# A change to a kernel

A Trainium2 kernel in raw Bass. Each change is traced through the code before it is run; then its result is given, and at the end why.

## The inputs

From the reference program:

~~~python
kernel_name = 'mk_cond_seq_d4_seqx_r2_5f41d9'
~~~

The reference program's inputs, by name, type and shape:

~~~text
x: float32 [2, 2048, 512]
cond_2048: float32 [2, 1024]
mask_BxS_ff1: float32 [2, 2048]
mask_BxS_ik0: int32 [2, 2048]
mask_BxSx1_fk1: float32 [2, 2048, 1]
L0_cond_ln_g: float32 [512]
L0_cond_ln_b: float32 [512]
L0_cond_ada_w: float32 [1536, 1024]
L0_cond_ada_b: float32 [1536]
L0_cond_in_proj_w: float32 [2048, 512]
L0_cond_conv_w: float32 [1024, 4]
L0_cond_conv_b: float32 [1024]
L0_cond_x_proj_w: float32 [96, 1024]
L0_cond_dt_proj_w: float32 [1024, 64]
L0_cond_dt_proj_b: float32 [1024]
L0_cond_A_log: float32 [1024, 16]
L0_cond_D_param: float32 [1024]
L0_cond_out_proj_w: float32 [512, 1024]
L1_cond_norm_w: float32 [512]
L1_cond_norm_b: float32 [512]
L1_cond_q_w: float32 [512, 512]
L1_cond_q_b: float32 [512]
L1_cond_k_w: float32 [512, 512]
L1_cond_k_b: float32 [512]
L1_cond_v_w: float32 [512, 512]
L1_cond_v_b: float32 [512]
L1_cond_emb_w: float32 [1024, 1024]
L1_cond_emb_b: float32 [1024]
L1_cond_sb_norm_w: float32 [512]
L1_cond_sb_norm_b: float32 [512]
L1_cond_out_w: float32 [512, 512]
L1_cond_out_b: float32 [512]
L2_cond_norm_scale: float32 [512]
L2_cond_norm_bias: float32 [512]
L2_cond_Wq: float32 [512, 512]
L2_cond_bq: float32 [512]
L2_cond_Wk: float32 [512, 512]
L2_cond_bk: float32 [512]
L2_cond_Wv: float32 [512, 512]
L2_cond_bv: float32 [512]
L2_cond_film_emb_W: float32 [1024, 1024]
L2_cond_film_emb_b: float32 [1024]
L2_cond_film_norm_scale: float32 [512]
L2_cond_film_norm_bias: float32 [512]
L2_cond_film_out_W: float32 [512, 512]
L2_cond_film_out_b: float32 [512]
L3_cond_ln_w: float32 [512]
L3_cond_ln_b: float32 [512]
L3_cond_Wq: float32 [512, 512]
L3_cond_bq: float32 [512]
L3_cond_Wk: float32 [512, 512]
L3_cond_bk: float32 [512]
L3_cond_Wv: float32 [512, 512]
L3_cond_bv: float32 [512]
L3_cond_W_emb: float32 [1024, 1024]
L3_cond_b_emb: float32 [1024]
L3_cond_ln2_w: float32 [512]
L3_cond_ln2_b: float32 [512]
L3_cond_W_out: float32 [512, 512]
L3_cond_b_out: float32 [512]
~~~

## The kernel

This version passes the check below. Parts that the changes do not touch are left out, as marked.

~~~python
from contextlib import ExitStack
import concourse.bass as bass
from concourse import mybir
F32 = mybir.dt.float32
F32R = mybir.dt.float32r
I32 = mybir.dt.int32
ACT = mybir.ActivationFunctionType
ALU = mybir.AluOpType
AX = mybir.AxisListType
P = 128
NB = 2
S = 2048
D = 512
KD = D // P
CH = 512
NC_B = S // CH
# ... lines 17 to 42 left out
    def sb(self, name, shape, dt=F32):
        return self.ctx.enter_context(self.nc.sbuf_tensor(f"{self.stage}_{name}", shape, dt))
# ... lines 45 to 61 left out
def column(cols, name, first=0, count=None):
    at = 0
    for other, width in COLUMNS:
        if other == name:
            return cols[:, at + first:at + (width if count is None else first + count)]
        at += width
# ... lines 68 to 90 left out
def film_pe(nc, pe, f):
    pe.wait_ge(f.loaded, 16)
    silu = f.keep["silu"]
    for half in range(2):
        for k in range(KC):
            mm = nc.tensor.matmul(f.ps_row[half][0:NB, :], silu[:, k, :], f.w[:, k, half * D:(half + 1) * D],
# ... lines 97 to 101 left out
        mm = nc.tensor.transpose(f.ps[:, t, :], f.row[:, t * P:(t + 1) * P], f.keep["ident"][0:NB, 0:NB])
    mm.then_inc(f.made, 1)
def film_dve(nc, dve, f):
# ... lines 105 to 107 left out
    for half in range(2):
        dve.wait_ge(f.row_made, half + 1)
        nc.vector.tensor_copy(f.row[:, half * D:(half + 1) * D], f.ps_row[half][0:NB, :]).then_inc(f.row_copied, 1)
    dve.wait_ge(f.made, 1)
    for part in range(2):
        slot = part if f.layer else 1 - part
        nc.vector.tensor_tensor(f.proj[:, slot, :, :], f.ps[:, part * KD:(part + 1) * KD, :],
                                on_batches(column(cols, bias, part * KD, KD)), ALU.add).then_inc(f.biased, 1)
    dve.wait_ge(f.biased, 2)
    nc.vector.tensor_scalar(f.proj[:, 0, :, :], f.proj[:, 0, :, :], 1.0, None, ALU.add).then_inc(f.folded, 1)
# ... lines 118 to 121 left out
    nc.vector.tensor_tensor(col[:, 1, :, :], col[:, 1, :, :], f.proj[:, 1, :, :], ALU.add).then_inc(f.folded, 1)
    dve.wait_ge(f.folded, 3)
def stage_condition(nc, a, keep):
    with ExitStack() as ctx:
# ... lines 126 to 156 left out
        def _(dve):
# ... lines 158 to 160 left out
            for b in range(NB):
                nc.vector.tensor_tensor(keep["gate"][:, b, :], ps_gate[b][:, :], gate_b[:, :], ALU.add)
# ... lines 163 to 166 left out
def stage_mamba(nc, a, keep, out):
    with ExitStack() as ctx:
# ... lines 169 to 173 left out
        SLOTS = 3
        OUT_STEPS = [1, 4, 8, 11, 15, 18, 22, 25]
# ... lines 176 to 213 left out
        h = r.sb("h", [P, SLOTS, G, CH])
        hc = r.sb("hc", [P, SLOTS, G, CH])
# ... lines 216 to 270 left out
        def _(pool):
# ... lines 272 to 278 left out
            def chunk(b, c, first, more):
                it = b * NC_B + c
                for i in range(CG):
                    ct, g = divmod(i, NG)
                    pool.wait_ge(s["h_done"], it * CG + i + 1)
                    pool.wait_ge(s["sum_mm"], it * CG + max(i - SLOTS + 1, 0))
                    nc.gpsimd.tensor_tensor(hc[:, i % SLOTS, :, :], h[:, i % SLOTS, :, :],
# ... lines 286 to 294 left out
        def _(act):
# ... lines 296 to 301 left out
            for half in range(2):
                nc.scalar.activation(pick[half * BC_ROWS:(half + 1) * BC_ROWS, :], ident[0:BC_ROWS, 0:BC_ROWS],
# ... lines 304 to 309 left out
            def start(b):
                act.wait_ge(s["turned"], b * NC_B * KD)
                for i, v in enumerate((fa, fb)):
# ... lines 313 to 316 left out
            def chunk(b, c, first, more):
# ... lines 318 to 347 left out
                def save_state(i):
                    ct, g = divmod(i, NG)
                    act.wait_ge(s["h_done"], it * CG + i + 1)
                    nc.scalar.activation(state[:, ct, g * G:(g + 1) * G], h[:, i % SLOTS, :, CH - 1], ACT.Copy
# ... lines 352 to 356 left out
                for i in range(CG):
# ... lines 358 to 360 left out
                    if i >= SLOTS:
                        save_state(i - SLOTS)
                    else:
                        act.wait_ge(s["h_done"], it * CG)
                    for j in range(G):
                        n = g * G + j
                        last = nc.scalar.activation(da[i % SLOTS][:, j, :], dt[:, ct % 2, :], ACT.Exp, scale=a_neg[:, ct, n:n + 1])
# ... lines 368 to 378 left out
                for i in range(CG - SLOTS, CG):
# ... lines 380 to 383 left out
        def _(dve):
            def norm_stats(it):
# ... lines 386 to 396 left out
                nc.vector.tensor_scalar(var_eps[:, :], mv[:, :, 1], EPS, None, ALU.add).then_inc(s["var_done"], 1)
                own.end()
            def add_residual(b, it, t):
# ... lines 400 to 404 left out
                nc.vector.tensor_tensor(x_in[:, t, :], bank[t][:, :], x_in[:, t, :], ALU.add).then_inc(s["out_done"], 1)
# ... lines 406 to 417 left out
            def chunk(b, c, first, more):
# ... lines 419 to 421 left out
                for e in range(CT):
# ... lines 423 to 430 left out
                    own.inc(nc.vector.tensor_scalar(conv[:, w, :], x_ext[:, w, 0:CH], conv_w[:, e, 0:1], conv_b[:, e:e + 1],
                                                    ALU.mult, ALU.add))
                    for j in range(1, CONV):
                        own.wait()
                        last = nc.vector.scalar_tensor_tensor(out=conv[:, w, :], in0=x_ext[:, w, j:j + CH],
                                                              scalar=conv_w[:, e, j:j + 1], in1=conv[:, w, :],
                                                              op0=ALU.mult, op1=ALU.add)
# ... lines 438 to 443 left out
                def make_dt(ct):
                    dve.wait_ge(s["soft_done"], it * CT + ct + 1)
                    nc.vector.scalar_tensor_tensor(out=dt[:, ct % 2, :], in0=dt[:, ct % 2, :], scalar=0.0, in1=soft[:, :],
                                                   op0=ALU.max, op1=ALU.add).then_inc(s["dt_done"], 1)
# ... lines 448 to 455 left out
                def drive(i):
# ... lines 457 to 462 left out
                    dve.wait_ge(s["hc_done"], it * CG + max(i - SLOTS + 1, 0))
                    dve.wait_ge(s["state_saved"], it * CG + max(i - SLOTS + 1, 0))
                    own.inc(nc.vector.tensor_tensor(h[:, i % SLOTS, :, :], du[:, :].unsqueeze(1).to_broadcast([P, G, CH]),
                                                    bc[:, g * G:(g + 1) * G, :], ALU.mult))
                def read_y(ct):
                    dve.wait_ge(s["sum_mm"], it * CG + (ct + 1) * NG)
                    nc.vector.scalar_tensor_tensor(out=u[:, ct, :], in0=u[:, ct, :], scalar=d_par[:, ct:ct + 1],
                                                   in1=bank[4 + ct % 2][:, :], op0=ALU.mult, op1=ALU.add
                                                   ).then_inc(s["y_read"], 1)
                drive(0)
                for i in range(CG):
# ... lines 474 to 479 left out
                    for j in range(G):
                        last = nc.vector.tensor_tensor_scan(h[:, i % SLOTS, j, :], da[i % SLOTS][:, j, :], h[:, i % SLOTS, j, :],
                                                            state[:, ct, g * G + j:g * G + j + 1], ALU.mult, ALU.add)
# ... lines 483 to 500 left out
        def _(pe):
# ... lines 502 to 508 left out
            def project_back(it, t, half):
                if t == 0 and half == 0:
                    pe.wait_ge(s["wo_in"], (it + 1) * 16)
                    pe.wait_ge(s["gated"], (it + 1) * CT)
                for k in range(half * CT // 2, (half + 1) * CT // 2):
                    mm = nc.tensor.matmul(bank[t][:, :], zy[:, k, t * P:(t + 1) * P], w_out[:, k, :],
                                          start=(k == 0), stop=(k == CT - 1))
                if half:
# ... lines 517 to 521 left out
            def chunk(b, c, first, more):
# ... lines 523 to 550 left out
                for i in range(CG):
# ... lines 552 to 558 left out
                    for j in range(G):
                        mm = nc.tensor.matmul(bank[4 + ct % 2][:, :], ident[:, :], hc[:, i % SLOTS, j, :],
                                              start=(g == 0 and j == 0), stop=(g == NG - 1 and j == G - 1))
                    mm.then_inc(s["sum_mm"], 1)
                    if i in OUT_STEPS and not first:
                        t, half = divmod(OUT_STEPS.index(i), 2)
                        if t == 0 and half == 0:
                            pe.wait_ge(s["bc_act_done"], (it + 1) * N)
                            pe.wait_ge(s["bc_dve_done"], (it + 1) * N)
                        project_back(it - 1, t, half)
                    if i in Z_STEPS:
# ... lines 570 to 577 left out
                        elif e >= 2:
# ... lines 579 to 611 left out
def norm_dve(nc, dve, m, own, it, src):
# ... lines 613 to 621 left out
    nc.vector.tensor_scalar(m.var_eps[:, :], m.mv[:, :, 1], EPS, None, ALU.add).then_inc(m.var_done, 1)
# ... lines 623 to 644 left out
def take_film(nc, act, m, batch_film, film, b, film_set):
    act.wait_ge(m.turned, b * NC_B * KD)
    for i, v in enumerate(film):
# ... lines 648 to 655 left out
DH1 = D // H1
QT = S // P
NT = NB * QT
def stage_qkv(nc, a, keep, src, parts, mask_parts, v, spare):
    with ExitStack() as ctx:
# ... lines 661 to 721 left out
                        pe.wait_ge(w_in[which], 16)
                    pe.wait_ge(s["full_done"], it * NQ + i - 1) if i >= 2 else pe.wait_ge(s["full_done"], it * NQ)
                    for k in range(KD):
                        mm = nc.tensor.matmul(bank[2 + i % 2][:, :], w[which][:, k, mt * P:(mt + 1) * P], m.xn_t[:, k, :],
                                              start=(k == 0), stop=(k == KD - 1))
                    mm.then_inc(s["qk_mm"], 1)
                if more:
                    norm_pe(nc, pe, m, it + 1)
            with pe.Fori(0, NB) as b:
                each_chunk(pe, b, lambda it: norm_pe(nc, pe, m, it), chunk)
            pe.wait_ge(s["v_biased"], NCH * TT)
            pe.wait_ge(s["full_done"], NCH * NQ)
            for film in films:
                film_pe(nc, pe, film)
        @block.scalar
        def _(act):
            act.dma_start(v_b[:, :], row_on_all(a["L1_cond_v_b"])).then_inc(s["small_in"], 16)
            act.dma_start(mask[:, :], a["mask_ff1_columns"]).then_inc(s["small_in"], 16)
            act.dma_start(mrow[:, :], a["mask_BxS_ff1"].rearrange("b (t j) -> (b t) j", j=P)).then_inc(s["small_in"], 16)
            for i, n in ((2, "v"), (0, "q"), (1, "k")):
                act.dma_start(w[i][:, :, :], a[f"L1_cond_{n}_w"].rearrange("(k p) n -> p k n", p=P)).then_inc(w_in[i], 16)
            act.wait_ge(m.x_loaded, 16)
            for film in films:
                film_load(act, film, a)
            act.wait_ge(s["mask_done"], 1)
            nc.scalar.activation(mrow_parts[:, 0, :], mrow[:, :], ACT.Copy).then_inc(s["mask_done"], 1)
            def norm(it):
                act.wait_ge(s["qk_mm"], it * NQ)
                norm_act(nc, act, m, it, ACT.Identity, lambda k: g[:, k:k + 1], lambda k: bvec[:, k:k + 1])
            with act.Fori(0, NB) as b:
                def chunk(it, c, more):
                    for t in range(TT):
                        act.wait_ge(s["v_biased"], it * TT + t + 1)
                        nc.scalar.activation(v[:, bass.ds(c * TT + t, 1), bass.ds(b * D, D)].rearrange("p a d -> p (a d)"),
                                             vb[:, t % 2, :], ACT.Copy,
                                             scale=mask[:, bass.ds(it * TT + t, 1)]).then_inc(s["v_done"], 1)
                    for i in range(NQ):
                        which, mt = divmod(i, KD)
                        act.wait_ge(s["qk_mm"], it * NQ + i + 1)
                        act.wait_ge(s["second_done"], it * NQ + max(i - 1, 0))
                        nc.scalar.activation(full[:, i % 2, :], bank[2 + i % 2][:, :], ACT.Identity,
                                             bias=qk_bias[which][:, mt:mt + 1]).then_inc(s["full_done"], 1)
                        act.wait_ge(s["full_done"], it * NQ + i + 1)
                        act.wait_ge(stored[i % 2], (it * (NQ // 2) + i // 2) * 16)
                        nc.scalar.activation(pair[:, i % 2, 0, :], full[:, i % 2, :], ACT.Copy).then_inc(s["first_done"], 1)
                    if more:
                        norm(it + 1)
                each_chunk(act, b, norm, chunk)
        @block.vector
        def _(dve):
            dve.wait_ge(s["small_in"], 48)
            nc.vector.tensor_scalar(mrow[:, :], mrow[:, :], 1e6, -1e6, ALU.mult, ALU.add).then_inc(s["mask_done"], 1)
            dve.wait_ge(s["mask_done"], 2)
            nc.vector.tensor_tensor(mrow_parts[:, 1, :], mrow[:, :], mrow_parts[:, 0, :].bitcast(F32), ALU.subtract).then_inc(s["mask_done"], 1)
            def norm(it):
                own = Chain(dve, s["own_dve"], it, DVE_NORM)
                dve.wait_ge(m.x_loaded, (it + 1) * 16)
                norm_dve(nc, dve, m, own, it, lambda t: m.x[:, t, :])
                own.end()
            def chunk(it, c, more):
                for t in range(TT):
                    dve.wait_ge(s["v_mm"], it * TT + t + 1)
                    dve.wait_ge(s["v_done"], it * TT + max(t - 1, 0))
                    nc.vector.tensor_tensor(vb[:, t % 2, :], bank[t % 2][:, :], v_b[:, :], ALU.add).then_inc(s["v_biased"], 1)
                for i in range(NQ):
                    dve.wait_ge(s["first_done"], it * NQ + i + 1)
                    nc.vector.tensor_tensor(pair[:, i % 2, 1, :], full[:, i % 2, :], pair[:, i % 2, 0, :].bitcast(F32),
                                            ALU.subtract).then_inc(s["second_done"], 1)
                    if i == NORM_AT and more:
                        norm(it + 1)
            with dve.Fori(0, NB) as b:
                each_chunk(dve, b, norm, chunk)
            for film in films:
                film_dve(nc, dve, film)
def stage_attention(nc, a, keep, parts, mask_parts, v):
    with ExitStack() as ctx:
        r = Room(nc, ctx, "attn")
        ROWS_MAX, ROWS = 3 * DH1 + 2, 3 * DH1 + 4
        HALF = S // 2
        QB = S // CH
# ... lines 802 to 817 stand in the diff
        m_parts = r.sb("m_parts", [QT, 2, P], F32R)
        v_h = [r.sb(f"v_h{i}", [P, QT, DH1]) for i in range(3)]
        o_raw = r.sb("o_raw", [P, CH])
        o_t = r.sb("o_t", [P, CH])
        rden = r.sb("rden", [P, CH])
        ps_max = [r.ps(f"ps_max{i}", [P, CH]) for i in range(2)]
        ps_s = [r.ps(f"ps_s{i}", [P, HALF]) for i in range(2)]
# ... lines 825 to 831 stand in the diff
        NSTACK = 7
        def each_head(engine, head):
            head(0, 0, 0)
            with engine.Fori(0, (HEADS - 5) // 3) as i:
                for j in range(1, 4):
                    head(3 * i + j, j % 3, i + j // 3)
            for hd in range(HEADS - 4, HEADS):
                head(hd, hd % 3, hd // 3)
        def is_head(hd, which):
            return isinstance(hd, int) and hd == which
        def max_tiles(hd, u):
            ahead, i = (1, (u + LEAD) * PER) if u < TURN_MAX else (2, (u - TURN_MAX) * PER)
            if any(is_head(hd, HEADS - k) for k in range(1, ahead + 1)):
                return []
            return [(ahead, i + j) for j in range(PER)]
        BEFORE = NMAX + 1 + LEAD * PER
        EACH = NMAX + 2
        def bank_items(hd):
            items = []
            for u in range(QT):
                items += [("max", u, t) for t in max_tiles(hd, u)]
                if u == TURN_O and not is_head(hd, 0):
                    items.append(("turn_o", u, None))
                if u == TURN_MAX and not is_head(hd, HEADS - 1):
                    items.append(("turn_max", u, None))
            return items
        def first_item(hd):
            if is_head(hd, 0):
                return BEFORE
            if is_head(hd, HEADS - 1):
                return first_item(HEADS - 2) + len(bank_items(HEADS - 2))
            return hd * EACH + (BEFORE - 1)
        def item_at(hd, kind, u, j=0):
            mine = [n for n, (k, at, _) in enumerate(bank_items(hd)) if (k, at) == (kind, u)]
            parity = (BEFORE if is_head(hd, 0) else BEFORE - 1) % 2
            return first_item(hd) + mine[j], (parity + mine[j]) % 2
        @block.sync
        def _(sp):
            def load_stacks(hd, slot, b):
                f = (hd - b * H1) * DH1
                at = slice(b * S, (b + 1) * S)
                part = lambda which, p: parts[which, p, bass.ds(f, DH1), at]
                sp.dma_start(k_st[slot][0:DH1, :].bitcast(F32), part(1, 0)).then_inc(stack_in[slot], 16)
                sp.dma_start(k_st[slot][DH1:2 * DH1, :].bitcast(F32), part(1, 1)).then_inc(stack_in[slot], 16)
                sp.dma_start(k_st[slot][2 * DH1:3 * DH1, :].bitcast(F32), part(1, 0)).then_inc(stack_in[slot], 16)
                sp.dma_start(k_st[slot][3 * DH1:3 * DH1 + 2, :].bitcast(F32), mask_parts[:, at]).then_inc(stack_in[slot], 16)
                sp.dma_start(q_st[slot][0:DH1, :].bitcast(F32), part(0, 0)).then_inc(stack_in[slot], 16)
                sp.dma_start(q_st[slot][DH1:2 * DH1, :].bitcast(F32), part(0, 0)).then_inc(stack_in[slot], 16)
                sp.dma_start(q_st[slot][2 * DH1:3 * DH1, :].bitcast(F32), part(0, 1)).then_inc(stack_in[slot], 16)
            def max_rows(hd, slot):
                sp.wait_ge(s["m_second"], hd + 1)
                for i in range(2):
                    row = 3 * DH1 + 2 + i
                    sp.dma_start(q_st[slot][row:row + 1, :].bitcast(F32).rearrange("o (q j) -> o q j", j=P),
                                 m_parts[:, i, :].bitcast(F32)).then_inc(s["max_in"], 16)
            def turn(hd, slot, b):
                max_rows(hd, slot)
                sp.wait_ge(s["s_mm"], hd * QT * 2)
                load_stacks(hd + 2, (slot + 2) % 3, b)
            for hd in range(2):
                sp.wait_ge(s["rows_set"], hd + 1)
                load_stacks(hd, hd, 0)
            max_rows(0, 0)
            sp.wait_ge(s["rows_set"], 3)
            load_stacks(2, 2, 0)
            with sp.Fori(0, 4) as i:
                for j in range(3):
                    turn(3 * i + 1 + j, (1 + j) % 3, 0)
            turn(13, 13 % 3, 0)
            for hd in range(14, 17):
                turn(hd, hd % 3, 1)
            with sp.Fori(0, 4) as i:
                for j in range(3):
                    turn(3 * i + 17 + j, (17 + j) % 3, 1)
            turn(29, 29 % 3, 1)
            for hd in range(30, HEADS):
                max_rows(hd, hd % 3)
        @block.gpsimd
        def _(pool):
# ... lines 911 to 926 stand in the diff
        @block.tensor
        def _(pe):
            def max_mm(seq, bank, slot, nth, i):
                if i == 0:
                    pe.wait_ge(stack_in[slot], (nth + 1) * NSTACK * 16)
                if not (isinstance(seq, int) and seq < 2):
                    pe.wait_ge(s["bank_read"], seq - 1)
                qt, kc = divmod(i, QB)
                nc.tensor.matmul(ps_max[bank][:, :], q_st[slot][0:ROWS_MAX, qt * P:(qt + 1) * P],
                                 k_st[slot][0:ROWS_MAX, kc * CH:(kc + 1) * CH], start=True, stop=True).then_inc(s["bank_filled"], 1)
            def turn_max(seq, bank, hd):
                pe.wait_ge(s["m_done"], hd + 1)
                pe.wait_ge(s["bank_read"], seq - 1)
                nc.tensor.transpose(ps_max[bank][0:QT, 0:P], m_all[:, :], keep["ident"][:, :]).then_inc(s["bank_filled"], 1)
            def turn_o(seq, bank, hd):
                pe.wait_ge(s["o_scaled"], hd + 1)
                pe.wait_ge(s["bank_read"], seq - 1)
                for t in range(CH // P):
                    mm = nc.tensor.transpose(ps_max[bank][:, t * P:(t + 1) * P], o_t[:, t * P:(t + 1) * P], keep["ident"][:, :])
                mm.then_inc(s["bank_filled"], 1)
            def score_mm(hd, slot, kt, half):
                if kt == 0 and half == 0:
                    pe.wait_ge(s["max_in"], (hd + 1) * 32)
                if kt or not is_head(hd, 0):
                    pe.wait_ge(s["exp_done"], (hd * QT + kt - 1) * 2 + half + 1)
                for c in range(2):
                    q0 = half * HALF + c * CH
                    mm = nc.tensor.matmul(ps_s[half][:, c * CH:(c + 1) * CH], k_st[slot][0:ROWS, kt * P:(kt + 1) * P],
                                          q_st[slot][0:ROWS, q0:q0 + CH], start=True, stop=True)
                mm.then_inc(s["s_mm"], 1)
            def pv_mm(hd, slot, kt):
                if kt == 0:
                    pe.wait_ge(s["v_copied"], hd + 1)
                    if not is_head(hd, 0):
# ... lines 961 to 977 stand in the diff
                    def take_max(j):
                        if j < len(tiles):
                            ahead, i = tiles[j]
                            max_mm(*item_at(hd, "max", u, j), (slot + ahead) % 3, nth + (slot + ahead) // 3, i)
                    for half in range(2):
                        if u + 1 < QT:
                            score_mm(hd, slot, u + 1, half)
                        elif not is_head(hd, HEADS - 1):
# ... lines 986 to 995 stand in the diff
                        turn_o(*item_at(hd, "turn_o", u), hd - 1)
                    if u == TURN_MAX and not is_head(hd, HEADS - 1):
                        turn_max(*item_at(hd, "turn_max", u), hd + 1)
            for i in range(NMAX):
                max_mm(i, i % 2, 0, 0, i)
            turn_max(NMAX, NMAX % 2, 0)
            for i in range(LEAD * PER):
                max_mm(NMAX + 1 + i, (NMAX + 1 + i) % 2, 1, 0, i)
            for half in range(2):
# ... lines 1005 to 1011 stand in the diff
        def _(act):
            def first_part(seq, bank, hd):
                act.wait_ge(s["bank_filled"], seq + 1)
                if not is_head(hd, 0):
                    act.wait_ge(s["max_in"], hd * 32)
                nc.scalar.activation(m_parts[:, 0, :], ps_max[bank][0:QT, 0:P], ACT.Copy, scale=-1.0).then_inc(s["m_first"], 1)
            def exp(hd, kt, half):
# ... lines 1019 to 1025 stand in the diff
                if not is_head(hd, 0):
                    act.wait_ge(s["o_scaled"], hd)
                nc.scalar.activation(o_raw[:, :], ps_o[:, :], ACT.Copy).then_inc(s["o_copied"], 1)
            def head(hd, slot, nth):
                for u in range(QT):
                    for half in range(2):
                        if u + 1 < QT:
                            exp(hd, u + 1, half)
                        elif not is_head(hd, HEADS - 1):
                            exp(hd + 1, 0, half)
                    if u == TURN_MAX and not is_head(hd, HEADS - 1):
                        first_part(*item_at(hd, "turn_max", u), hd + 1)
                copy_o(hd)
            first_part(NMAX, NMAX % 2, 0)
            for half in range(2):
                exp(0, 0, half)
            each_head(act, head)
        @block.vector
        def _(dve):
            def reduce(seq, bank, slot, i):
                qt, kc = divmod(i, QB)
                dve.wait_ge(s["bank_filled"], seq + 1)
                nc.vector.tensor_reduce(mx[slot][:, qt, kc:kc + 1], ps_max[bank][:, :], AX.X, ALU.max).then_inc(s["bank_read"], 1)
            def all_max(seq, slot):
                dve.wait_ge(s["bank_read"], seq + 1)
                nc.vector.tensor_reduce(m_all[:, :], mx[slot][:, :, :], AX.X, ALU.max).then_inc(s["m_done"], 1)
            def second_part(bank, hd):
                dve.wait_ge(s["m_first"], hd + 1)
                nc.vector.scalar_tensor_tensor(out=m_parts[:, 1, :], in0=ps_max[bank][0:QT, 0:P], scalar=-1.0,
                                               in1=m_parts[:, 0, :].bitcast(F32), op0=ALU.mult, op1=ALU.subtract
                                               ).then_inc(s["m_second"], 1)
# ... lines 1057 to 1063 stand in the diff
                nc.vector.tensor_tensor(o_t[:, :], o_raw[:, :], rden[:, :], ALU.mult).then_inc(s["o_scaled"], 1)
            def read_o(seq, bank, hd):
                dve.wait_ge(s["bank_filled"], seq + 1)
                nc.vector.tensor_copy(v[:, :, bass.ds(hd * DH1, DH1)].rearrange("p (c t) e -> p c t e", c=QB),
                                      ps_max[bank][:, :].rearrange("p (t c e) -> p c t e", c=QB, e=DH1)).then_inc(s["bank_read"], 1)
            def head(hd, slot, nth):
                for u in range(QT):
                    if u == READ_DEN and not is_head(hd, 0):
                        scale_o(hd - 1)
                    for j, (ahead, i) in enumerate(max_tiles(hd, u)):
                        seq, bank = item_at(hd, "max", u, j)
                        reduce(seq, bank, (slot + ahead) % 3, i)
                        if i == NMAX - 1:
                            all_max(seq, (slot + ahead) % 3)
                    if u == TURN_O and not is_head(hd, 0):
                        read_o(*item_at(hd, "turn_o", u), hd - 1)
                    if u == TURN_MAX and not is_head(hd, HEADS - 1):
                        second_part(item_at(hd, "turn_max", u)[1], hd + 1)
            for t in range(3):
                nc.vector.memset(q_st[t][3 * DH1:ROWS, :].bitcast(F32), 1.0)
                nc.vector.memset(k_st[t][3 * DH1:ROWS, :].bitcast(F32), 1.0).then_inc(s["rows_set"], 1)
            for i in range(NMAX):
                reduce(i, i % 2, 0, i)
            all_max(NMAX - 1, 0)
            second_part(NMAX % 2, 0)
            for i in range(LEAD * PER):
                reduce(NMAX + 1 + i, (NMAX + 1 + i) % 2, 1, i)
            each_head(dve, head)
            scale_o(HEADS - 1)
            last = first_item(HEADS - 1) + len(bank_items(HEADS - 1))
            read_o(last, last % 2, HEADS - 1)
def stage_out(nc, a, keep, film, w_name, b_name, y, src, out):
    with ExitStack() as ctx:
        r = Room(nc, ctx, f"out{film}")
        m = Norm(r, keep)
        w = r.sb("w", [P, KD, D])
        bias = r.sb("bias", [P, D])
        x_res = r.sb("x_res", [P, 4, D])
        bank = [r.ps(f"bank{i}", [P, CH]) for i in range(4)]
        batch_film = r.sb("batch_film", [P, 2, KD])
        names = "weights_in residual_in film_set o_mm biased out_done stored own_dve"
        s = {n: r.sem(n) for n in names.split()}
        fa, fb = keep["film"][:, film, 0], keep["film"][:, film, 1]
        film_3 = Film(r, keep, 3, r.sb("film3_w", [P, KC, 2 * D])[:, :, :], bank)
        block = ctx.enter_context(nc.Block())
        @block.sync
        def _(sp):
            sp.dma_start(w[:, :, :], a[w_name].rearrange("(k p) n -> p k n", p=P)).then_inc(s["weights_in"], 16)
            sp.dma_start(bias[:, :], row_on_all(a[b_name])).then_inc(s["weights_in"], 16)
            film_load(sp, film_3, a)
            with sp.Fori(0, NCH) as it:
                sp.wait_ge(s["stored"], it * 16 * TT)
                sp.dma_start(x_res[:, :, :], src[bass.ds(it * CH, CH), :].rearrange("(t p) d -> p t d", p=P)).then_inc(s["residual_in"], 16)
                for t in range(TT):
                    sp.wait_ge(s["out_done"], it * TT + t + 1)
                    sp.dma_start(out[bass.ds(it * CH + t * P, P), :], x_res[:, t, :]).then_inc(s["stored"], 16)
            sp.wait_ge(s["stored"], NCH * TT * 16)
        @block.gpsimd
        def _(pool):
            with pool.Fori(0, NCH) as it:
                norm_pool(nc, pool, m, it)
        @block.tensor
        def _(pe):
            pe.wait_ge(s["weights_in"], 32)
            def chunk(it, c, more):
                pe.wait_ge(m.turned, (it + 1) * KD)
                for t in range(TT):
                    pe.wait_ge(s["out_done"], it * TT)
                    for k in range(KD):
                        mm = nc.tensor.matmul(bank[t][:, :], m.xn_t[:, k, t * P:(t + 1) * P], w[:, k, :],
                                              start=(k == 0), stop=(k == KD - 1))
                    mm.then_inc(s["o_mm"], 1)
                if more:
                    norm_pe(nc, pe, m, it + 1)
            with pe.Fori(0, NB) as b:
                each_chunk(pe, b, lambda it: norm_pe(nc, pe, m, it), chunk)
            pe.wait_ge(s["out_done"], NCH * TT)
            film_pe(nc, pe, film_3)
        @block.scalar
        def _(act):
            with act.Fori(0, NB) as b:
                take_film(nc, act, m, batch_film, (fa, fb), b, s["film_set"])
                def norm(it):
                    act.wait_ge(s["o_mm"], it * TT)
                    norm_act(nc, act, m, it, ACT.Silu, lambda k: batch_film[:, 0, k:k + 1], lambda k: batch_film[:, 1, k:k + 1])
                each_chunk(act, b, norm, lambda it, c, more: norm(it + 1) if more else None)
        @block.vector
        def _(dve):
            dve.wait_ge(s["weights_in"], 32)
            with dve.Fori(0, NB) as b:
                def norm(it, c):
                    own = Chain(dve, s["own_dve"], it, DVE_NORM)
                    norm_dve(nc, dve, m, own, it, lambda t: y[:, bass.ds(c * TT + t, 1), bass.ds(b * D, D)].rearrange("p a d -> p (a d)"))
                    own.end()
                def chunk(it, c, more):
                    for t in range(TT):
                        dve.wait_ge(s["o_mm"], it * TT + t + 1)
                        nc.vector.tensor_tensor(bank[t][:, :], bank[t][:, :], bias[:, :], ALU.add).then_inc(s["biased"], 1)
                        dve.wait_ge(s["biased"], it * TT + t + 1)
                        dve.wait_ge(s["residual_in"], (it + 1) * 16)
                        nc.vector.tensor_tensor(x_res[:, t, :], bank[t][:, :], x_res[:, t, :], ALU.add).then_inc(s["out_done"], 1)
# ... lines 1165 to 1168 left out
def stage_linear(nc, a, keep, layer, heads, names_of, int_mask, over_v, src, out):
    with ExitStack() as ctx:
# ... lines 1171 to 1179 left out
        k_t = r.sb("k_t", [P, KD, S])
        q_t = r.sb("q_t", [P, KD, S])
# ... lines 1182 to 1200 left out
        names = ("small_in blocks_set mask_set q_mm q_biased q_max q_exp q_done q_turned qt_done k_mm k_done k_reduced v_mm "
                 "v_biased v_done mask_loaded mask_made kmax_done kexp_done k_scaled k_turned kn_act kn_dve kv_mm kv_done y_mm "
                 "o_mm biased out_done residual_in stored film_set own_dve own_norm own2_dve")
# ... lines 1204 to 1240 left out
        def _(pe):
            with pe.Fori(0, NB) as b:
# ... lines 1243 to 1311 left out
                for c in range(NC_B):
# ... lines 1313 to 1317 left out
                    for t in range(TT):
# ... lines 1319 to 1321 left out
                        mm.then_inc(s["o_mm"], 1)
        @block.scalar
        def _(act):
            act.dma_start(mask_in[:, :], a["mask_ik0_columns" if int_mask else "mask_fk1_columns"]).then_inc(s["small_in"], 16)
            for i, n in enumerate(("bq", "bv", "bo")):
# ... lines 1327 to 1330 left out
            with act.Fori(0, NB) as b:
# ... lines 1332 to 1358 left out
                for c in range(NC_B):
                    it = b * NC_B + c
                    act.wait_ge(s["o_mm"], it * TT)
# ... lines 1362 to 1364 left out
        def _(dve):
# ... lines 1366 to 1371 left out
            with dve.Fori(0, NB) as b:
# ... lines 1373 to 1377 left out
                def chunk(it, c, more):
# ... lines 1379 to 1383 left out
                    else:
                        nc.vector.tensor_scalar(mask_add[:, :], mask_row[:, :], 1e6, -1e6, ALU.mult, ALU.add).then_inc(s["mask_made"], 1)
                    dve.wait_ge(s["q_turned"], it * KD)
                    for t in range(TT):
                        dve.wait_ge(s["q_mm"], it * TT + t + 1)
                        nc.vector.tensor_tensor(q[:, t, :], mb[t % 2][:, :], rows[:, 0, :], ALU.add).then_inc(s["q_biased"], 1)
# ... lines 1390 to 1395 left out
                    for t in range(TT):
                        dve.wait_ge(s["v_mm"], it * TT + t + 1)
                        dve.wait_ge(s["v_done"], it * TT + max(t - 1, 0))
                        nc.vector.tensor_tensor(vb[:, t % 2, :], mb[2 + t % 2][:, :], rows[:, 1, :], ALU.add).then_inc(s["v_biased"], 1)
                        if t == 1:
                            dve.wait_ge(s["q_exp"], it + 1)
                            own.inc(nc.vector.tensor_reduce(q_den[:, :], heads_view, AX.X, ALU.add))
# ... lines 1403 to 1407 left out
                    for mt in range(KD):
                        dve.wait_ge(s["k_mm"], it * KD + mt + 1)
                        nc.vector.scalar_tensor_tensor(out=k_t[:, mt, bass.ds(c * CH, CH)], in0=mb[mt % 2][:, :], scalar=k_bias[:, mt:mt + 1],
                                                       in1=mask_add[:, :], op0=ALU.add, op1=ALU.add).then_inc(s["k_done"], 1)
# ... lines 1412 to 1445 left out
                for c in range(NC_B):
# ... lines 1447 to 1449 left out
                    for t in range(TT):
                        dve.wait_ge(s["o_mm"], it * TT + t + 1)
                        sums = y_banks(c)[t]
                        nc.vector.tensor_tensor(sums[:, :], sums[:, :], rows[:, 2, :], ALU.add).then_inc(s["biased"], 1)
                        dve.wait_ge(s["biased"], it * TT + t + 1)
                        dve.wait_ge(s["residual_in"], (it + 1) * 16)
                        nc.vector.tensor_tensor(x_res[:, t, :], sums[:, :], x_res[:, t, :], ALU.add).then_inc(s["out_done"], 1)
# ... lines 1457 to 1461 left out
def build(nc, a, out):
    with ExitStack() as ctx:
        def sb(name, shape):
            return ctx.enter_context(nc.sbuf_tensor(name, shape, F32))
# ... lines 1466 to 1473 left out
        x1, x2, x3 = (dram(f"x_after_L{i}", [NB * S, D]) for i in range(3))
        qk_parts = dram("qk_parts", [2, 2, D, NB * S])
        mask_parts = dram("mask_parts", [2, NB * S])
# ... lines 1477 to 1487 left out
def kernel(**inputs):
# ... lines 1489 to 1512 left out
    out = nc.dram_tensor("out", (NB, S, D), F32, kind="ExternalOutput").ap()
# ... lines 1514 to 1516 left out
~~~

## The check

Each version is built for the chip and then run in the instruction-level simulator with its race detector on. The run must end, and the outputs must be finite and agree with the reference within bounds. A version can fail by a data race, a semaphore race, a deadlock, NaN or inf, wrong values, a read of memory that it has not written, or a refusal by the build. The simulator fills memory that was never written with NaN and refuses most reads of bytes that still belong to an earlier tile.

## Change 1, to the kernel above

~~~diff
--- before.py
+++ after.py
@@ -802,16 +802,13 @@
         NMAX = QT * QB
         PER = NMAX // QT
         LEAD = 3
-        PAIRS = QT // 2
         SLOTS = 4
         HEADS = NB * H1
         TURN_MAX = QT - LEAD
-        READ_DEN, TURN_O = 2, 3
-        DEN_LAG = 3
+        READ_DEN, TURN_O = 1, 2
         q_st = [r.sb(f"q_stack{i}", [ROWS, S], F32R) for i in range(3)]
         k_st = [r.sb(f"k_stack{i}", [ROWS, S], F32R) for i in range(3)]
         prob = [r.sb(f"prob{i}", [P, S]) for i in range(SLOTS)]
-        pair_sum = [r.sb(f"pair_sum{i}", [P, S]) for i in range(2)]
         ones = r.sb("ones", [P, DH1])
         mx = [r.sb(f"mx{i}", [P, QT, QB]) for i in range(3)]
         m_all = r.sb("m_all", [P, QT])
@@ -825,7 +822,7 @@
         ps_o = r.ps("ps_o", [P, CH])
         ps_d = r.ps("ps_d", [P, CH])
         names = ("ones_set rows_set max_in bank_filled bank_read m_done m_first m_second s_mm exp_done "
-                 "o_mm o_copied sum_done den_mm den_read o_scaled v_copied")
+                 "o_mm o_copied den_read o_scaled v_copied")
         s = {n: r.sem(n) for n in names.split()}
         stack_in = [r.sem(f"stack_in{i}") for i in range(3)]
         block = ctx.enter_context(nc.Block())
@@ -911,16 +908,9 @@
             def take_v(hd, slot):
                 nc.gpsimd.tensor_copy(v_h[slot][:, :, :], v[:, :, bass.ds(hd * DH1, DH1)]).then_inc(s["v_copied"], 1)
             def head(hd, slot, nth):
-                for p in range(PAIRS):
-                    if p >= 2 or not is_head(hd, 0):
-                        pool.wait_ge(s["den_mm"], hd * PAIRS + p - 1)
-                    for half in range(2):
-                        at = slice(half * HALF, (half + 1) * HALF)
-                        pool.wait_ge(s["exp_done"], (hd * QT + 2 * p + 1) * 2 + half + 1)
-                        nc.gpsimd.tensor_tensor(pair_sum[p % 2][:, at], prob[2 * p % SLOTS][:, at], prob[(2 * p + 1) % SLOTS][:, at],
-                                                ALU.add).then_inc(s["sum_done"], 1)
-                    if p == PAIRS // 2 and not is_head(hd, HEADS - 1):
-                        take_v(hd + 1, (slot + 1) % 3)
+                if not is_head(hd, HEADS - 1):
+                    pool.wait_ge(s["o_mm"], hd * QT + QT // 2)
+                    take_v(hd + 1, (slot + 1) % 3)
             nc.gpsimd.memset(ones[:, :], 1.0).then_inc(s["ones_set"], 1)
             take_v(0, 0)
             each_head(pool, head)
@@ -961,17 +951,14 @@
                         pe.wait_ge(s["o_copied"], hd)
                 pe.wait_ge(s["exp_done"], (hd * QT + kt) * 2 + 2)
                 for c in range(QB):
-                    mm = nc.tensor.matmul(ps_o[c * DH1:(c + 1) * DH1, :], v_h[slot][:, kt, :],
+                    nc.tensor.matmul(ps_o[c * DH1:(c + 1) * DH1, :], v_h[slot][:, kt, :],
+                                     prob[kt % SLOTS][:, c * CH:(c + 1) * CH], start=(kt == 0), stop=(kt == QT - 1))
+                if kt == 0 and not is_head(hd, 0):
+                    pe.wait_ge(s["den_read"], hd)
+                for c in range(QB):
+                    mm = nc.tensor.matmul(ps_d[c * DH1:(c + 1) * DH1, :], ones[:, :],
                                           prob[kt % SLOTS][:, c * CH:(c + 1) * CH], start=(kt == 0), stop=(kt == QT - 1))
                 mm.then_inc(s["o_mm"], 1)
-            def den_mm(hd, p):
-                if p == 0 and not is_head(hd, 0):
-                    pe.wait_ge(s["den_read"], hd)
-                pe.wait_ge(s["sum_done"], (hd * PAIRS + p) * 2 + 2)
-                for c in range(QB):
-                    mm = nc.tensor.matmul(ps_d[c * DH1:(c + 1) * DH1, :], ones[:, :],
-                                          pair_sum[p % 2][:, c * CH:(c + 1) * CH], start=(p == 0), stop=(p == PAIRS - 1))
-                mm.then_inc(s["den_mm"], 1)
             def head(hd, slot, nth):
                 for u in range(QT):
                     tiles = max_tiles(hd, u)
@@ -986,10 +973,6 @@
                             score_mm(hd + 1, (slot + 1) % 3, 0, half)
                         take_max(half)
                     pv_mm(hd, slot, u)
-                    if u >= DEN_LAG and (u - DEN_LAG) % 2 == 0:
-                        den_mm(hd, (u - DEN_LAG) // 2)
-                    elif u < DEN_LAG and u % 2 == 1 and not is_head(hd, 0):
-                        den_mm(hd - 1, PAIRS + (u - DEN_LAG) // 2)
                     take_max(2)
                     take_max(3)
                     if u == TURN_O and not is_head(hd, 0):
@@ -1005,7 +988,6 @@
                 score_mm(0, 0, 0, half)
             pe.wait_ge(s["ones_set"], 1)
             each_head(pe, head)
-            den_mm(HEADS - 1, PAIRS - 1)
             last = first_item(HEADS - 1) + len(bank_items(HEADS - 1))
             turn_o(last, last % 2, HEADS - 1)
         @block.scalar
@@ -1019,7 +1001,6 @@
                 act.wait_ge(s["s_mm"], (hd * QT + kt) * 2 + half + 1)
                 if kt >= SLOTS or not is_head(hd, 0):
                     act.wait_ge(s["o_mm"], hd * QT + kt - SLOTS + 1)
-                    act.wait_ge(s["sum_done"], (hd * PAIRS + (kt - SLOTS) // 2) * 2 + half + 1)
                 nc.scalar.activation(prob[kt % SLOTS][:, half * HALF:(half + 1) * HALF], ps_s[half][:, :], ACT.Exp).then_inc(s["exp_done"], 1)
             def copy_o(hd):
                 act.wait_ge(s["o_mm"], (hd + 1) * QT)
@@ -1057,7 +1038,7 @@
                 dve.wait_ge(s["m_second"], hd + 1)
                 dve.sem_inc(s["bank_read"], 1)
             def scale_o(hd):
-                dve.wait_ge(s["den_mm"], (hd + 1) * PAIRS)
+                dve.wait_ge(s["o_mm"], (hd + 1) * QT)
                 nc.vector.reciprocal(rden[:, :], ps_d[:, :]).then_inc(s["den_read"], 1)
                 dve.wait_ge(s["den_read"], hd + 1)
                 dve.wait_ge(s["o_copied"], hd + 1)
~~~

### Trace

1. Hunks in order.
   - Constants: `PAIRS`, `DEN_LAG` and `pair_sum` (two [P, S] SBUF tensors) go. `READ_DEN, TURN_O` move from 2, 3 to 1, 2.
   - Semaphores: `sum_done` and `den_mm` go.
   - Pool `head`: the pair sums go. One wait on `o_mm` stands before `take_v(hd + 1, ...)`.
   - PE `pv_mm`: four `ps_o` matmuls, then a wait on `den_read` at kt 0, then four `ps_d` matmuls from `ones` and `prob`, with `o_mm` on the last. `den_mm` goes.
   - PE `head`: the `den_mm` calls go, as does the trailing one.
   - ACT `exp`: the `sum_done` wait goes.
   - DVE `scale_o`: waits on `o_mm` instead of `den_mm`.

2. Numbers. QT = 2048/128 = 16, QB = 2048/512 = 4, NMAX = 64, PER = 4, LEAD = 3, TURN_MAX = 13, BEFORE = 64 + 1 + 12 = 77, EACH = 66. The loads give 16 heads per batch (`turn(14, ..., 1)` loads head 16 with batch 1), so DH1 = 32 and HEADS = 32. `ps_o` and `ps_d` rows `c * DH1` each start a separate quadrant.

3. Does the new `ps_d` group keep its sum? Each of the four quadrants gets `start` at kt 0 and none until the next head. The Trainium skill's PSUM page says a first matmul clears the bits of its bank in the quadrants it writes, so the four chains do not clear one another. `ps_o` and `ps_d` are separate tensors of one full 2 KiB bank each. Together with `ps_max` (2) and `ps_s` (2 x 2) they fill 8 banks, as before. Operands are `ones` [P, 32] and `prob` [P, 512], both F32 SBUF. `ones` is written by the pool memset, and PE waits `ones_set` 1 before `each_head`. Legal and initialised.

4. Is `prob` still protected without `sum_done`? Its readers are now only PE matmuls. `exp(0, 4, half)` writes slot 0 after `o_mm` >= 1, which the last `ps_d` matmul of kt 0 raises. The TensorE page says matmuls complete in program order, so the `ps_o` reads are done too. A middle trip, kt = 9: it waits for 6, so kt 5 is finished, the last user of slot 1. For head 1, kt 0: 16 - 3 = 13, so kt 12 of head 0 is finished, slot 0. This closes.

5. Pool: head 0 waits `o_mm` >= 8, then copies head 1's v into slot 1. PE for head 1 waits `v_copied` >= 2. Slot reuse: head 2's pass writes slot 0 for head 3 after `o_mm` >= 40, which is past all of head 0. This closes.

6. Head 0 on PE: the `den_read` wait is skipped by `not is_head(hd, 0)`. All 16 `pv_mm` calls can run, raising `o_mm` to 16. ACT's `copy_o(0)` waits for 16 and raises `o_copied` to 1. Head 0 does not block on the new lines.

7. Head 1 on PE, u = 0. `first_item(1)` = 66 + 76 = 142. Check: head 0 starts at 77 and has 64 max tiles and one `turn_max`, so 77 + 65 = 142; agreed. `max_tiles(1, 0)` is ahead 1, i = 12..15, four tiles, items 142 to 145.
   - The half loop issues `score_mm` for kt 1 and `take_max(half)`: items 142 and 143. Item 143 waits `bank_read` >= 142, which covers items up to 141. Both go.
   - Then `pv_mm(hd, slot, u)`. It waits `v_copied` 2, `o_copied` 1 and `exp_done` 34, all reachable. The `ps_o` matmuls go.
   - Then `pe.wait_ge(s["den_read"], hd)` needs `den_read` >= 1.
   - Only after this come `take_max(2)` and `take_max(3)`: items 144 and 145.

8. Who raises `den_read`? The increment is `nc.vector.reciprocal(rden[:, :], ps_d[:, :]).then_inc(s["den_read"], 1)` in `scale_o`. For head 0 that is the call `scale_o(hd - 1)` in DVE `head(1)` at `u == READ_DEN`, now u = 1. Question: does DVE reach u = 1 without items 144 and 145?

9. DVE `head(1)`, u = 0: the `READ_DEN` test is false. The loop over `max_tiles(1, 0)` calls `reduce` for all four tiles. Items 142 and 143 are filled and reduced. Item 144 runs `dve.wait_ge(s["bank_filled"], seq + 1)`, that is >= 145. PE has filled items 0 to 143, so the value is 144. The increment to 145 belongs to `take_max(2)`, behind the blocked wait on PE.

10. The cycle is thus: PE waits `den_read` >= 1, which DVE gives at u = 1; DVE waits at u = 0 for `bank_filled` 145, which PE gives after `pv_mm`. Can another source fill either? `bank_filled` is raised only by `max_mm`, `turn_max` and `turn_o`, all on PE. `den_read` is raised only in `scale_o`; the other call, `scale_o(HEADS - 1)`, comes after all heads. ACT and Pool raise neither. The waits sit in each engine's own stream, so nothing later passes them. The cycle is unavoidable.

11. Why the earlier arrangement did not do this: there the `den_read` wait sat in `den_mm(hd, 0)` at u = 3, after `pv_mm` of u = 3, while DVE read at u = 2 before that step's tiles and needed from PE the tiles of u = 0 and 1 and the last `den_mm` of the head before, issued at u = 1. Those were already issued by PE. The change moves the PE wait to u = 0 but the DVE read only to u = 1.

12. Remaining places. `TURN_O` = 2: the item order is tiles of u = 2, then `turn_o`, on PE (`take_max(3)` before `turn_o`) and on DVE alike, so numbering agrees. `scale_o`'s wait for `o_mm` >= 16 covers the final `ps_d` matmul. `pair_sum` has no reader left in the printed lines, and memory use shrinks.

13. Weighing: no race or unwritten read was found in head 0, and every schedule reaches head 1 of the attention stage, where PE and DVE wait on each other for ever. The forecast is a hang at the first key tile of the second head.

Verdict before the run: it deadlocks (chance of passing: 2 in 100).

### Result

The version deadlocked.

~~~text
DeadlockException: Deadlock detected!
simulate(): machine quiescent with 22 timeline(s) still parked — deadlock:
  Core 0: DVE waits for PE, PE waits for DVE.
  The program has branches, so an instruction said to be still to come may never run.
  Core 0: DVE is stuck at I-15890 (TensorReduce, kernel.py:1029): attn_bank_filled (Sem103) is 144 and must be >= 145. PE I-10991 (Matmult, kernel.py:925) adds 1 on each pass of its loop, and PE is stuck in that loop at I-11011; 385 more instructions would add to it.
  Core 0: PE is stuck at I-11011 (Matmult, kernel.py:959): attn_den_read (Sem112) is 0 and must be >= 1. DVE I-15898 (Reciprocal, kernel.py:1042) would add 1, but comes 4 instructions after I-15890, where DVE is stuck; 7 more instructions would add to it.
  Core 0: SP is stuck at I-10106 (DMACopy, kernel.py:882): attn_m_second (Sem107) is 2 and must be >= 3. DVE I-16125 (TensorScalarPtr, kernel.py:1035) would add 1, but comes 116 instruct
~~~

## Trying a fix

Steps 9 and 10 found this: `attn_bank_filled` 144 against 145 is DVE at item 144; `attn_den_read` 0 against 1 is PE before `take_max(2)`. Change 1 set `READ_DEN` to 1; `den_read` must be raised before the reductions of u = 0, so `READ_DEN` becomes 0.

~~~diff
--- before.py
+++ after.py
@@ -806,5 +806,5 @@
         HEADS = NB * H1
         TURN_MAX = QT - LEAD
-        READ_DEN, TURN_O = 1, 2
+        READ_DEN, TURN_O = 0, 2
         q_st = [r.sb(f"q_stack{i}", [ROWS, S], F32R) for i in range(3)]
         k_st = [r.sb(f"k_stack{i}", [ROWS, S], F32R) for i in range(3)]
~~~

At head 1, DVE now calls `scale_o(0)` before item 144. Its waits, `o_mm` 16 and `o_copied` 1, need only head 0's matmuls and `copy_o(0)`, whose inputs all precede PE's blocked wait. Later heads repeat this. `TURN_O` still follows, item numbers stay, and `o_t` was read before `read_o` of the preceding head. The remaining risk is a hidden race in the new sum path or in left-out lines. Chance of passing: 90 in 100.

The patched version passed the check.

The run confirms the cure in the simulator; the patched version was not run on a chip. The cause says `den_read` "must be raised before the reductions of u = 0", but only item 144 and later tiles need that: PE fills 142 and 143 before its wait. So `scale_o` between the second and third tile would also do. The patch gives up the chance to reduce those two while `o_copied` is pending.

## Why change 1 failed

Each engine's stream blocks at its own wait, as the code is written. What an engine needs from another engine before it raises a semaphore therefore has to be issued before that other engine's wait for the semaphore. Before the change, the wait in `den_mm(hd, 0)` came at u = 3, after all that DVE needed. A chip would hang too (not run): the Trainium skill's page on debugging hangs lists unsatisfiable semaphore waits as a cause.

The trace in hindsight. The forecast was right, and steps 7 to 10 decided it and hold. Recounted: 13 x 4 + 3 x 4 = 64 tiles plus one `turn_max` gives 65, and 77 + 65 = 142.

The result bears out step 6: PE got through head 0 and stopped at `den_read` >= 1. The deadlocked run does not reach later trips, but the patched version keeps the `prob`, `take_v` and `ps_d` lines of steps 3 to 5 and passed the check.

To carry over. When a change adds a semaphore wait or moves one earlier in an engine's stream, or moves the increment that it waits for later, list what the waiting engine still issues after the wait, in the same trip or a later one, and check that the engine raising the semaphore needs none of that first, starting with the first trip where the wait is not skipped.
